# A change to a kernel

A Trainium2 kernel in raw Bass. Each change is traced through the code before it is run; then its result is given, and at the end why.

## The inputs

From the reference program:

~~~python
kernel_name = 'mk_decoder_preln_d1_seqx_r4_0ad0e3'
~~~

The reference program's inputs, by name, type and shape:

~~~text
x: float32 [8, 512, 256]
ctx_512: float32 [8, 512, 128]
L0_attn_W_qkv: float32 [768, 256]
L0_attn_b_qkv: float32 [768]
L0_attn_W_out: float32 [256, 256]
L0_attn_b_out: float32 [256]
L0_xattn_Wk: float32 [256, 256]
L0_xattn_bk: float32 [256]
L0_xattn_Wq: float32 [256, 256]
L0_xattn_bq: float32 [256]
L0_xattn_Wv: float32 [256, 256]
L0_xattn_bv: float32 [256]
L0_xattn_Wck: float32 [128, 256]
L0_xattn_bck: float32 [256]
L0_xattn_Wcq: float32 [256, 256]
L0_xattn_bcq: float32 [256]
L0_xattn_Wcv: float32 [128, 256]
L0_xattn_bcv: float32 [256]
L0_xattn_Wp: float32 [256, 256]
L0_xattn_bp: float32 [256]
L0_ffn_Wg: float32 [256, 16]
L0_ffn_w1: float32 [16, 256, 1024]
L0_ffn_w2: float32 [16, 1024, 256]
~~~

## The kernel

This version passes the check below. Parts that the changes do not touch are left out, as marked.

~~~python
from contextlib import ExitStack
import numpy as np
import concourse.bass as bass
from concourse import mybir
F32 = mybir.dt.float32
F16 = mybir.dt.float16
BF16 = mybir.dt.bfloat16
U32 = mybir.dt.uint32
ALU = mybir.AluOpType
ACT = mybir.ActivationFunctionType
AX_X = mybir.AxisListType.X
P = 128
NB, T, D, DC = 8, 512, 256, 128
H, HD = 16, 16
TT = T // P
FT = D // P
GH = 4
NG = H // GH
SLOTS = NG * TT * 2
S_UNITS = H * TT
LEAD = 12
E, CAP, F = 16, NB * T // 16, 1024
FF = F // P
STACK = 96
MROWS = STACK + 2
MSCALE = 1024.0
SM_SCALE = HD ** -0.5
P_RING = 4
# ... lines 29 to 36 stand in the diff
    def at(self, sem, k=0):
        return self.base[sem] + self.i * self.stride.get(sem, 0) + k if self.stride.get(sem, 0) \
            else self.base[sem] + k
    def batch(self, ahead=0):
        n = self.n + ahead
        if n < NB:
            return n + self.dn * self.i if self.dn else n
        b = (n - NB) // 2
        return b + (self.dn // 2) * self.i if self.dn else b
    def counts(self):
        c, run, prep, had = {}, self.kind is not None, self.nxt, self.prev is not None
# ... lines 48 to 58 left out
            c[s] = int(had)
        c["recip_stored"] = 16 * int(had)
# ... lines 61 to 79 stand in the diff
        c["zT_out"] = 2 * rt
        c["route_dve"] = ROUTE_STEPS * rt
        c["route_exp"] = c["onehot_out"] = c["index_out"] = rt
        c["scattered"] = 16 * TT * rt
# ... lines 84 to 131 stand in the diff
        cycle = {}
        for b in bodies:
# ... lines 134 to 152 left out
def need(eng, sem, value):
    if not isinstance(value, int) or value > 0:
        eng.wait_ge(sem, value)
def build(nc, a):
    blocks, total = plan()
    ctx = ExitStack()
    with ctx:
        def sb(name, shape, dt):
            return ctx.enter_context(nc.sbuf_tensor(name, shape, dt))
        def sem(name):
            return ctx.enter_context(nc.semaphore(name))
        parts_dram = nc.dram_tensor("parts_scratch", [2, 2, 2, D, T], F16).ap()
# ... lines 165 to 168 left out
        psK = ctx.enter_context(nc.psum_tensor("psK", [P, 2, 2, T], F32))
        psO = ctx.enter_context(nc.psum_tensor("psO", [P, T], F32))
        psM = ctx.enter_context(nc.psum_tensor("psM", [P, T], F32))
        X = sb("X", [P, NB, TT * D], F32)
        stack = sb("stack", [P, 2, 2, H * T], F16)
        probs = sb("probs", [P, P_RING, 2, T], F32)
        V = sb("V", [P, 2, TT, H * 2 * HD], F32)
        parts = sb("parts", [P, 2, FT, 2, T], F16)
        xn = sb("xn", [P, TT, D], F32)
        xT = sb("xT", [P, FT, T], F32)
        U = sb("U", [P, 2, T], F32)
# ... lines 180 to 185 left out
        wx = sb("wx", [P, 4, FT, D], F32)
# ... lines 187 to 190 left out
        rope_cs = shared[:, 0:1024].rearrange("p (s t) -> p s t", s=2)
        rope_x = shared[:, 1024:2048].rearrange("p (s t) -> p s t", s=2)
        rope_c = shared[:, 2048:2560]
        rope_s = shared[:, 2560:3072]
        wqkv = shared[:, 3072:4608].rearrange("p (k n) -> p k n", k=FT)
        attn_b = shared[:, 0:1024].rearrange("p (f t) -> p f t", f=FT)
        ctx_sb = shared[:, 1024:1536].rearrange("p (t c) -> p t c", t=TT)
        ctxT = shared[:, 1536:2048]
        zT = shared[:, 2048:3072].rearrange("p (f t) -> p f t", f=FT)
# ... lines 200 to 209 stand in the diff
        ident_h = sb("ident_h", [P, P], F16)
        negmax = sb("negmax", [P, 2, S_UNITS // NG], F32)
# ... lines 212 to 236 left out
        x0_in, x_in, w_in, w1_in0, cst_in = (sem(n) for n in ("x0_in", "x_in", "w_in", "w1_in0", "cst_in"))
        zeroed, rows_zero, stack_set0, stack_set1, cst_set, v_ones, misc_set = (
            sem(n) for n in ("zeroed", "rows_zero", "stack_set0", "stack_set1", "cst_set", "v_ones", "misc_set"))
# ... lines 240 to 251 left out
        def stack_of(parity, q_or_k):
            return stack[:, parity, q_or_k, :].rearrange("p (h t) -> p h t", h=H)
# ... lines 254 to 259 left out
        def _(sp):
# ... lines 261 to 273 left out
            for n in range(1, NB):
                sp.dma_start(X[:, n, :].rearrange("p (t d) -> p t d", t=TT),
                             a["x"][n].rearrange("(t p) d -> p t d", p=P)).then_inc(x_in, 16)
            sp.dma_start(wo1[:, :, :], a["W_out_T"].rearrange("(k p) n -> p k n", p=P)).then_inc(w_in, 16)
            for j, name in enumerate(("L0_xattn_Wq", "L0_xattn_Wk", "L0_xattn_Wv", "L0_xattn_Wcq")):
                sp.dma_start(wx[:, j, :, :], a[name].rearrange("(k p) n -> p k n", p=P)).then_inc(w_in, 16)
            sp.dma_start(wc[:, 0, :], a["L0_xattn_Wck"]).then_inc(w_in, 16)
            sp.dma_start(wc[:, 1, :], a["L0_xattn_Wcv"]).then_inc(w_in, 16)
            sp.dma_start(wp[:, :, :], a["L0_xattn_Wp"].rearrange("(k p) n -> p k n", p=P)).then_inc(w_in, 16)
            sp.dma_start(wg[:, :, :], a["L0_ffn_Wg"].rearrange("(k p) n -> p k n", p=P)).then_inc(w_in, 16)
            sp.wait_ge(zeroed, 1)
            for j in range(2):
                sp.dma_start(rows_dram.rearrange("(j p r) d -> j p (r d)", j=2, p=P)[j],
# ... lines 287 to 299 stand in the diff
                        prev = g == NG - 1 and b.prev and t == 1
                        if not (mine or prev):
                            continue
                        k = (1 if b.prev else 0) + g + 1 if mine else 1
                        sp.wait_ge(s["av_out"], b.at("av_out", k))
                        if mine and g == 0:
                            need(sp, s["attn_out"], b.at("attn_out", int(b.prev is not None)))
                        for i in range(GH):
                            h = GH * g + i
                            sp.dma_start(packed[HD * (h % 8):HD * (h % 8 + 1), h // 8, :],
# ... lines 310 to 316 stand in the diff
                        for ft in range(FT):
# ... lines 318 to 338 stand in the diff
                            sp.dma_start(w2_sb[c], a["L0_ffn_w2"][c].rearrange("(k p) m -> p k m", p=P)).then_inc(w2_in[c], 16)
            sp.wait_ge(s["scattered"], total["scattered"])
# ... lines 341 to 362 left out
            for n in range(NB):
                sp.wait_ge(got_used, n * TT + TT)
                sp.dma_start(a["out"][n].rearrange("(t p) d -> p t d", p=P),
                             X[:, n, :].rearrange("p (t d) -> p t d", t=TT)).then_inc(out_stored, 16)
            sp.wait_ge(out_stored, 16 * NB)
        @block.tensor
        def _(pe):
            pe.wait_ge(cst_set, 7)
            pe.wait_ge(w1_in0, 16 * 13)
            for b in stretches(pe, blocks):
# ... lines 373 to 383 stand in the diff
                            pe.wait_ge(s["stack_in"], b.at("stack_in", 128))
                        need(pe, s["max_done"], b.at("max_done", k - 1))
                        n = (qt + 1) * P if kind == "B" else T
                        out = psS[:, u % 2, 0:n]
                        mm = nc.tensor.matmul(out, stack_of(par, 0)[0:STACK, h, qt * P:(qt + 1) * P],
                                              stack_of(par, 1)[0:STACK, h, 0:n], start=True, stop=kind != "B",
                                              skip_group_check=kind == "B")
                        if kind == "B":
# ... lines 392 to 397 stand in the diff
                            pe.wait_ge(s[f"negmax_in_{g % 2}"], b.at(f"negmax_in_{g % 2}", (0, 32, 32, 64)[g]))
                        need(pe, s["exp_done"], b.at("exp_done", t - 1))
                        q0 = q_from(b.kind, kt)
                        for i in range(2):
                            h = GH * g + 2 * hp + i
                            mm = nc.tensor.matmul(psK[:, t % 2, i, q0:T],
# ... lines 404 to 406 left out
                            if b.kind == "B":
                                mm = nc.tensor.matmul(psK[:, t % 2, i, q0:q0 + P], ident_bf, mask_k, start=False,
                                                      stop=True, skip_group_check=True)
                        mm.then_inc(s["scores_k"], 1)
                    if t % 2 and (b.kind if t > 1 else b.prev):
                        mine = t > 1
# ... lines 413 to 421 left out
                        for i in range(GH):
                            mm = nc.tensor.matmul(psO[32 * i:32 * i + 32, q0:T], v_of(par)[:, kt, GH * g + i, :],
# ... lines 424 to 429 stand in the diff
                        freed = b.freed(idx - 1)
# ... lines 431 to 437 stand in the diff
                        elif name == "ctxT":
                            pe.wait_ge(s["ctx_in"], b.at("ctx_in", 16))
                            for tt in range(TT):
                                mm = nc.tensor.transpose(psM[:, tt * P:(tt + 1) * P], ctx_sb[:, tt, :], ident)
# ... lines 442 to 463 stand in the diff
                                out = psM[:, i * D:(i + 1) * D]
                                if b.nxt == "C":
                                    mm = nc.tensor.matmul(out, ctxT[:, tt * P:(tt + 1) * P], wc[:, 1, :], start=True, stop=True)
                                    continue
                                for k in range(FT):
                                    w = wqkv[:, k, 2 * D:3 * D] if b.nxt == "A" else wx[:, 2, k, :]
                                    mm = nc.tensor.matmul(out, xT[:, k, tt * P:(tt + 1) * P], w, start=k == 0, stop=k == FT - 1)
                        elif name == "negmax":
# ... lines 472 to 474 left out
                            for qt in range(TT):
                                mm = nc.tensor.transpose(mrow_ps[0:2 * GH, qt * P:(qt + 1) * P],
# ... lines 477 to 551 left out
        def _(act):
            act.wait_ge(rows_zero, 32)
            act.wait_ge(w1_in0, 16 * 13)
            for b in stretches(act, blocks):
                np_ = 1 - b.parity
                jobs = b.jobs()
                for t in range(SLOTS):
                    if b.kind:
# ... lines 560 to 562 left out
                        if t >= 4:
                            need(act, s["av_done"], b.at("av_done", k))
                        elif b.prev:
# ... lines 566 to 571 stand in the diff
                            if name == "xT":
                                need(act, s["v_out"], b.at("v_out"))
                                nc.scalar.copy(xT[:, j, :], psM[:, :]).then_inc(s["xT_out"], 1)
                            elif name == "zT":
                                nc.scalar.copy(zT[:, j, :], psM[:, :]).then_inc(s["zT_out"], 1)
                            elif name == "ctxT":
# ... lines 578 to 585 stand in the diff
                                else:
                                    if j == 0:
                                        need(act, s["parts_stored"], b.at("parts_stored"))
                                    nc.scalar.activation(parts[:, qk, ft, 0, :], psM[:, :], ACT.Identity, bias=bias
                                                         ).then_inc(s["hi_out"], 1)
                            else:
# ... lines 592 to 594 left out
                                if b.kind:
                                    before = {1: (0, 0), 2: (1, 32), 3: (0, 32), 0: (1, 64)}[g]
                                    need(act, s[f"negmax_in_{before[0]}"], b.at(f"negmax_in_{before[0]}", before[1]))
                                nc.scalar.copy(mrows[:, :], psM[0:2 * GH, 0:T // 2].bitcast(F16)
                                               ).then_inc(s["negmax_rows"], 1)
                                act.wait_ge(s["negmax_rows"], b.at("negmax_rows", k))
                                par = b.parity if j else np_
# ... lines 602 to 608 stand in the diff
                            nc.scalar.copy(parts[:, j % 2, j // 2, 0, :], rope_s).then_inc(s["hi_out"], 1)
                        if name == "logits" and slot == t:
                            act.wait_ge(s["route_dve"], b.at("route_dve", 2))
                            nc.scalar.activation(rt[:, 1, :], rt[:, 0, :], ACT.Exp).then_inc(s["route_exp"], 1)
            def out_rows(e, c):
                act.wait_ge(rowsT_done, e + 1)
                need(act, hid_done, e * 4 - 4)
                nc.scalar.copy(rowsT[c].rearrange("p m s -> p (m s)"), psR[c]).then_inc(rowsT_out, 1)
# ... lines 617 to 634 left out
        def _(dve):
            nc.vector.memset(probs[:, :, :, :], 0.0).then_inc(zeroed, 1)
            nc.vector.memset(minus_half[:, :], -0.5).then_inc(misc_set, 1)
            nc.vector.memset(filled[:, :], 0.0).then_inc(misc_set, 1)
# ... lines 639 to 645 stand in the diff
                             ).then_inc(cst_set, 1)
            dve.wait_ge(cst_set, 7)
            nc.vector.memset(stack[64:96, 0, :, :], 0.0).then_inc(stack_set0, 1)
# ... lines 649 to 657 stand in the diff
                    nc.vector.tensor_tensor(lnt[:, 0, :], mean_e, mean_o, ALU.add)
                    nc.vector.tensor_tensor(lnt[:, 1, :], mean_e, mean_o, ALU.subtract)
                    nc.vector.tensor_tensor(lnt[:, 2, :], ss_e, ss_o, ALU.add).then_inc(s["ln_step"], 1)
                    dve.wait_ge(s["ln_step"], b.at("ln_step", 3 * k - 2))
                    nc.vector.tensor_tensor(lnt[:, 3, :], lnt[:, 1, :], lnt[:, 1, :], ALU.mult).then_inc(s["ln_step"], 1)
                    nc.vector.tensor_scalar(lnt[:, 5, :], lnt[:, 0, :], 0.5, None, ALU.mult)
                    dve.wait_ge(s["ln_step"], b.at("ln_step", 3 * k - 1))
                    nc.vector.scalar_tensor_tensor(out=lnt[:, 4, :], in0=lnt[:, 3, :], scalar=D / 4.0, in1=lnt[:, 2, :],
                                                   op0=ALU.mult, op1=ALU.add).then_inc(s["ln_step"], 1)
# ... lines 667 to 687 stand in the diff
                        kind = has_s(b, later)
# ... lines 689 to 697 left out
                    if (b.kind and t in (4, 12, 20)) or (b.nxt and t == 28):
                        g = (t // 8 + 1) % NG
                        k = t // 8 + 1 if b.kind else 1
                        done = 2 * (t - 4) + 8 if b.kind else 16
                        view = negmax[:, g % 2, :].rearrange("p (h q) -> p q h", h=GH)
                        dve.wait_ge(s["max_done"], b.at("max_done", done))
# ... lines 704 to 706 left out
                        dve.wait_ge(s["negmax_hi"], b.at("negmax_hi", k))
# ... lines 708 to 758 stand in the diff
                                tt = 2 * j + i
# ... lines 760 to 764 left out
                        elif name == "out":
                            dve.wait_ge(s["jobs_done"], done)
# ... lines 767 to 774 stand in the diff
                            dve.wait_ge(s["route_dve"], b.at("route_dve", k))
                        def wide(j):
                            return rt[:, j, :].rearrange("p (t e) -> p t e", e=E)
                        def over(j):
# ... lines 779 to 790 stand in the diff
                            chain(nc.vector.tensor_tensor(wide(2), wide(1), over(2), ALU.mult), 5)
                            chain(nc.vector.tensor_reduce(rs[:, 3, :], wide(2), AX_X, ALU.max), 6)
                            chain(nc.vector.tensor_tensor(wide(3), wide(2), over(3), ALU.is_ge), 7)
                            chain(nc.vector.scalar_tensor_tensor(out=rt[:, 4, :], in0=rt[:, 3, :], scalar=-1000.0,
                                                                 in1=expert_no, op0=ALU.mult, op1=ALU.add), 8)
# ... lines 796 to 802 stand in the diff
                            chain(nc.vector.tensor_tensor(filled[:, :], psM[:, TT * E:(TT + 1) * E], filled[:, :], ALU.add), 12)
                            chain(nc.vector.tensor_tensor(wide(1), wide(0), wide(5), ALU.mult), 13)
# ... lines 805 to 829 left out
            for n in range(NB):
                dve.wait_ge(got_in[n % P_RING], 16 * TT * (n // P_RING + 1))
                for tt in range(TT):
                    xs = X[:, n, tt * D:(tt + 1) * D]
# ... lines 834 to 837 left out
        def _(pool):
            pool.wait_ge(misc_set, 2)
            pool.wait_ge(w1_in0, 16 * 13)
            def rstd_of(b, k):
                need(pool, s["ln_var"], b.at("ln_var", k))
# ... lines 843 to 858 stand in the diff
                        pool.wait_ge(s["packed_1"], b.at("packed_1", 128))
                        if b.prev == "C":
# ... lines 861 to 865 left out
                        else:
                            dst = attn[:, :, :] if b.prev == "A" else attn_b
# ... lines 868 to 884 stand in the diff
                        pool.wait_ge(s["index_out"], b.at("index_out", 1))
                        for tt in range(TT):
# ... lines 887 to 890 left out
            for c in range(2):
                pool.wait_ge(eo_stored[c], 16 * (E // 2))
            for n in range(NB):
                if n >= P_RING:
                    pool.wait_ge(got_used, TT * (n - P_RING + 1))
                for tt in range(TT):
                    nc.gpsimd.indirect_dma_start(
                        out=got[:, n % P_RING, tt * D:(tt + 1) * D], out_offset=None, in_=expert_dram[:, :],
                        in_offset=bass.IndirectOffsetOnAxis(ap=gather_from[:, n, tt:tt + 1], axis=0)
                    ).then_inc(got_in[n % P_RING], 16)
# ... lines 901 to 919 stand in the diff
    import concourse.bacc as _bacc
# ... lines 921 to 923 left out
    consts, rope = _constants()
# ... lines 925 to 940 left out
~~~

## The check

Each version is built for the chip and then run in the instruction-level simulator with its race detector on. The run must end, and the outputs must be finite and agree with the reference within bounds. A version can fail by a data race, a semaphore race, a deadlock, NaN or inf, wrong values, a read of memory that it has not written, or a refusal by the build. The simulator fills memory that was never written with NaN and refuses most reads of bytes that still belong to an earlier tile.

## Change 1, to the kernel above

~~~diff
--- before.py
+++ after.py
@@ -29,8 +29,9 @@
 NEG = -1e30
 LN_EPS = 1e-5
 class Body:
-    def __init__(self, kind, prev, nxt, parity, n, dn=0, route=False):
-        self.kind, self.prev, self.nxt, self.parity, self.route = kind, prev, nxt, parity, route
+    def __init__(self, kind, prev, nxt, nx2, n, dn=0, route=False):
+        self.kind, self.prev, self.nxt, self.nx2, self.route = kind, prev, nxt, nx2, route
+        self.parity = n % 2
         self.fin = prev if prev in ("A", "C") else None
         self.n, self.dn = n, dn
         self.base, self.stride, self.i = {}, {}, 0
@@ -61,19 +62,20 @@
         c["recip_in"] = 16 * FT * int(had)
         c["attn_mul"] = int(self.prev == "C")
         c["jobs_done"] = len(self.jobs())
-        ln = int(prep in ("A", "B"))
+        ln = int(self.nx2 in ("A", "B"))
         rt = int(self.route)
         c["bn_done"] = c["ln_var"] = c["ln_rstd"] = c["ln_out"] = ln + rt
         c["ln_step"] = 3 * (ln + rt)
         c["x_bias"] = ln
         c["xT_out"] = 2 * ln
-        c["ctx_in"] = 16 * int(prep == "C")
-        c["ctxT_out"] = int(prep == "C")
-        rope = 4 * int(prep == "A")
+        c["ctx_in"] = 16 * int(self.nx2 == "C")
+        c["ctxT_out"] = int(self.nx2 == "C")
+        rope = 4 * int(self.nx2 == "A")
         for s in ("rope_in", "rope_cos", "rope_sin", "rope_out"):
             c[s] = rope
-        c["hi_out"] = c["lo_out"] = 4 if prep else 0
-        c["parts_stored"] = 64 if prep else 0
+        c["swap_in"] = 32 * rope
+        c["hi_out"] = c["lo_out"] = 4 if self.nx2 else 0
+        c["parts_stored"] = 64 if self.nx2 else 0
         c["stack_in"] = 128 if prep else 0
         c["v_out"] = 4 if prep else 0
         c["x_out"] = 2 if self.fin else 0
@@ -84,48 +86,46 @@
         return c
     def jobs(self):
         out = []
-        if self.nxt == "A":
-            out += [(2, "xT", 0), (3, "xT", 1), (4, "proj", 0), (5, "proj", 1), (6, "rope", 0), (7, "rope", 1),
-                    (8, "proj", 2), (9, "proj", 3), (10, "rope", 2), (11, "rope", 3), (14, "v", 0), (15, "v", 1)]
-        if self.nxt == "B":
-            out += [(2, "xT", 0), (3, "xT", 1)]
-        if self.nxt == "C":
-            out += [(2, "ctxT", 0)]
-        if self.nxt in ("B", "C"):
-            out += [(4, "proj", 0), (5, "proj", 1), (6, "proj", 2), (7, "proj", 3), (9, "v", 0), (10, "v", 1)]
+        if self.nxt:
+            out += [(2, "v", 0), (4, "v", 1), (29, "negmax", 0)]
         if self.kind:
             out += [(5, "negmax", 1), (13, "negmax", 2), (21, "negmax", 3)]
-        if self.nxt:
-            out += [(29, "negmax", 0)]
+        if self.nx2 in ("A", "B"):
+            out += [(7, "xT", 0), (9, "xT", 1), (11, "proj", 0), (14, "proj", 1), (17, "proj", 2), (20, "proj", 3)]
+        if self.nx2 == "C":
+            out += [(7, "ctxT", 0), (9, "proj", 0), (11, "proj", 1), (14, "proj", 2), (17, "proj", 3)]
         if self.fin:
-            out += [(16, "out", 0), (17, "out", 1)]
+            out += [(23, "out", 0), (25, "out", 1)]
         if self.route:
-            out += [(22, "zT", 0), (23, "zT", 1), (24, "logits", 0), (27, "count", 0)]
+            out += [(19, "zT", 0), (20, "zT", 1), (22, "logits", 0), (25, "count", 0)]
         return sorted(out, key=lambda j: j[0])
     def freed(self, idx):
         if idx < 0:
-            return ("negmax_rows" if self.nxt or self.kind else "route_dve"), 0
+            return ("rope_in" if self.n < 0 else "negmax_rows" if self.kind else "route_dve"), 0
         _, name, j = self.jobs()[idx]
         if name == "proj":
-            return ("rope_in" if self.nxt == "A" else "lo_out"), j + 1
+            return ("rope_in" if self.nx2 == "A" else "lo_out"), j + 1
         if name == "negmax":
             return "negmax_rows", (j if j else 4) if self.kind else 1
         return {"xT": ("xT_out", j + 1), "ctxT": ("ctxT_out", 1), "zT": ("zT_out", j + 1), "v": ("v_out", 2 * j + 2),
-                "rope": ("rope_sin", j + 1), "out": ("x_out", j + 1), "logits": ("route_dve", 2),
+                "out": ("x_out", j + 1), "logits": ("route_dve", 2),
                 "count": ("route_dve", 12)}[name]
 ROUTE_STEPS = 20
 def plan():
     blocks = [
-        (1, [Body(None, None, "A", 1, -1)]),
-        (1, [Body("A", None, "A", 0, 0)]),
-        (3, [Body("A", "A", "A", 1, 1, 2), Body("A", "A", "A", 0, 2, 2)]),
-        (1, [Body("A", "A", "B", 1, 7)]),
-        (1, [Body("B", "A", "C", 0, 8)]),
-        (1, [Body("C", "B", "B", 1, 9)]),
-        (6, [Body("B", "C", "C", 0, 10, 2), Body("C", "B", "B", 1, 11, 2, route=True)]),
-        (1, [Body("B", "C", "C", 0, 22)]),
-        (1, [Body("C", "B", None, 1, 23, route=True)]),
-        (1, [Body(None, "C", None, 0, 24, route=True)]),
+        (1, [Body(None, None, None, "A", -2)]),
+        (1, [Body(None, None, "A", "A", -1)]),
+        (1, [Body("A", None, "A", "A", 0)]),
+        (2, [Body("A", "A", "A", "A", 1, 2), Body("A", "A", "A", "A", 2, 2)]),
+        (1, [Body("A", "A", "A", "A", 5)]),
+        (1, [Body("A", "A", "A", "B", 6)]),
+        (1, [Body("A", "A", "B", "C", 7)]),
+        (1, [Body("B", "A", "C", "B", 8)]),
+        (1, [Body("C", "B", "B", "C", 9)]),
+        (6, [Body("B", "C", "C", "B", 10, 2), Body("C", "B", "B", "C", 11, 2, route=True)]),
+        (1, [Body("B", "C", "C", None, 22)]),
+        (1, [Body("C", "B", None, None, 23, route=True)]),
+        (1, [Body(None, "C", None, None, 24, route=True)]),
     ]
     total = {}
     for times, bodies in blocks:
@@ -200,10 +200,9 @@
         bias_v = sb("bias_v", [P, 3, D], F32)
         bias_o = sb("bias_o", [P, 2, D], F32)
         bias_qk = sb("bias_qk", [P, 6, FT], F32)
-        consts = sb("consts", [P, 5 * P + TT * E], F32)
+        consts = sb("consts", [P, 4 * P + TT * E], F32)
         ident = consts[:, 0:P]
-        rot = consts[:, P:2 * P]
-        expert_no = consts[:, 5 * P:5 * P + TT * E]
+        expert_no = consts[:, 4 * P:4 * P + TT * E]
         halves = sb("halves", [P, 4, P], BF16)
         ident_bf, mask_q, mask_k, tri = (halves[:, j, :] for j in range(4))
         ones_bf = sb("ones_bf", [P, P], BF16)
@@ -287,13 +286,13 @@
                              probs[:, :, :, :].rearrange("p r h t -> p (r h t)")).then_inc(rows_zero, 16)
             for b in stretches(sp, blocks):
                 np_ = 1 - b.parity
-                last = {}
+                jobs = b.jobs()
                 for t in range(SLOTS):
-                    if t == 0 and b.nxt == "C":
+                    if t == 0 and b.nx2 == "C":
                         need(sp, s["ctxT_out"], b.at("ctxT_out"))
-                        if b.n == 8:
+                        if b.n == 7:
                             sp.wait_ge(s["lo_out"], b.at("lo_out"))
-                        sp.dma_start(ctx_sb, a["ctx"][bass.ds(b.batch(1), 1)].rearrange("o (t p) c -> p (o t) c", p=P)
+                        sp.dma_start(ctx_sb, a["ctx"][bass.ds(b.batch(2), 1)].rearrange("o (t p) c -> p (o t) c", p=P)
                                      ).then_inc(s["ctx_in"], 16)
                     for g in range(NG):
                         mine = g < NG - 1 and b.kind and t == 8 * g + 9
@@ -310,7 +309,7 @@
                                          U[32 * i:32 * i + HD, g % 2, :]).then_inc(s[f"packed_{g % 2}"], 16)
                             sp.dma_start(sums[8 * h:8 * h + 8, :],
                                          U[32 * i + HD:32 * i + HD + 1, g % 2, :]).then_inc(s[f"packed_{g % 2}"], 16)
-                    if t == 3 and b.prev:
+                    if t == 4 and b.prev:
                         sp.wait_ge(s["recip_done"], b.at("recip_done", 1))
                         sp.dma_start(recip_dram.rearrange("h (c t) -> (h c) t", c=8), recip[:, :]).then_inc(s["recip_stored"], 16)
                         sp.wait_ge(s["recip_stored"], b.at("recip_stored", 16))
@@ -318,21 +317,27 @@
                             sp.dma_start(recipB[:, ft, :],
                                          recip_dram.rearrange("(f h o) t -> f h o t", f=FT, o=1)[ft].to_broadcast([8, HD, T])
                                          ).then_inc(s["recip_in"], 16)
-                    if b.nxt:
-                        for j, at in enumerate((9, 10, 13, 14) if b.nxt == "A" else (4, 5, 6, 7)):
-                            if t == at:
-                                ft, qk = j // 2, j % 2
-                                sp.wait_ge(s["lo_out"], b.at("lo_out", j + 1))
-                                sp.dma_start(parts_dram[np_, qk, :, ft * P:(ft + 1) * P, :].rearrange("s p t -> p s t"),
-                                             parts[:, qk, ft, :, :]).then_inc(s["parts_stored"], 16)
-                        if t == (14 if b.nxt == "A" else 8):
-                            sp.wait_ge((stack_set0, stack_set1)[np_], 2)
-                            need(sp, s["parts_stored"], b.at("parts_stored", 64))
-                            for qk, slots in ((0, (0, 0, 1, 1)), (1, (0, 1, 0, 1))):
-                                for j, part in enumerate(slots):
-                                    sp.dma_start(stack_of(np_, qk)[HD * j:HD * (j + 1), :, :],
-                                                 parts_dram[np_, qk, part].rearrange("(h d) t -> d h t", d=HD)
-                                                 ).then_inc(s["stack_in"], 16)
+                    if b.nxt and t == 2:
+                        sp.wait_ge((stack_set0, stack_set1)[np_], 2)
+                        sp.wait_ge(s["parts_stored"], b.at("parts_stored"))
+                        for qk, slots in ((0, (0, 0, 1, 1)), (1, (0, 1, 0, 1))):
+                            for j, part in enumerate(slots):
+                                sp.dma_start(stack_of(np_, qk)[HD * j:HD * (j + 1), :, :],
+                                             parts_dram[np_, qk, part].rearrange("(h d) t -> d h t", d=HD)
+                                             ).then_inc(s["stack_in"], 16)
+                    for slot, name, j in jobs:
+                        if name != "proj":
+                            continue
+                        ft, qk = j // 2, j % 2
+                        if b.nx2 == "A" and t == slot:
+                            sp.wait_ge(s["rope_in"], b.at("rope_in", j + 1))
+                            need(sp, s["lo_out"], b.at("lo_out", j))
+                            for o in range(2):
+                                sp.dma_start(rope_s[o::2, :], rope_x[1 - o::2, j % 2, :]).then_inc(s["swap_in"], 16)
+                        if t == slot + (3 if b.nx2 == "A" else 1):
+                            sp.wait_ge(s["lo_out"], b.at("lo_out", j + 1))
+                            sp.dma_start(parts_dram[b.parity, qk, :, ft * P:(ft + 1) * P, :].rearrange("s p t -> p s t"),
+                                         parts[:, qk, ft, :, :]).then_inc(s["parts_stored"], 16)
                     if b.n == 23 and t == 16:
                         for c in range(2):
                             sp.dma_start(w1_sb[c], a["L0_ffn_w1"][c].rearrange("(k p) f -> p k f", p=P)).then_inc(w1_in[c], 16)
@@ -373,11 +378,11 @@
                 np_ = 1 - b.parity
                 jobs = b.jobs()
                 for t in range(SLOTS):
-                    for j in range(2):
+                    def maxima(j):
                         later, u, k = s_unit(b, t, j)
                         kind = has_s(b, later)
                         if not kind:
-                            continue
+                            return
                         par = np_ if later else b.parity
                         h, qt = u // TT, u % TT
                         if later and u == 0:
@@ -392,6 +397,7 @@
                             mm = nc.tensor.matmul(psS[:, u % 2, n - P:n], ident_bf, mask_q, start=False, stop=True,
                                                   skip_group_check=True)
                         mm.then_inc(s["scores_q"], 1)
+                    maxima(0)
                     if b.kind:
                         g, kt, hp = t // 8, t % 8 // 2, t % 2
                         if t % 8 == 0:
@@ -424,6 +430,7 @@
                                                   probs[:, (unit + i // 2) % P_RING, i % 2, q0:T],
                                                   start=kt == 0, stop=kt == TT - 1, skip_group_check=True)
                         mm.then_inc(s["av_done"], 1)
+                    maxima(1)
                     for idx, (slot, name, j) in enumerate(jobs):
                         if slot != t:
                             continue
@@ -431,7 +438,7 @@
                         need(pe, s[freed[0]], b.at(*freed))
                         if name == "xT" or name == "zT":
                             route = name == "zT"
-                            ln_no = int(b.nxt in ("A", "B")) + 1 if route else 1
+                            ln_no = int(b.nx2 in ("A", "B")) + 1 if route else 1
                             pe.wait_ge(s["ln_out"], b.at("ln_out", ln_no))
                             for tt in range(TT):
                                 mm = nc.tensor.transpose(psM[:, tt * P:(tt + 1) * P], xn[:, tt, j * P:(j + 1) * P], ident)
@@ -442,22 +449,20 @@
                         elif name == "proj":
                             ft, qk = j // 2, j % 2
                             if j == 0:
-                                pe.wait_ge(w_in, 16 * 9) if b.nxt != "A" else None
-                                if b.nxt != "C":
+                                if b.nx2 != "A":
+                                    pe.wait_ge(w_in, 16 * 9)
+                                if b.nx2 != "C":
                                     pe.wait_ge(s["xT_out"], b.at("xT_out", 2))
-                            if b.nxt == "C" and qk == 1:
+                            if b.nx2 == "C" and qk == 1:
                                 pe.wait_ge(s["ctxT_out"], b.at("ctxT_out", 1))
                                 mm = nc.tensor.matmul(psM[:, :], wc[:, 0, ft * P:(ft + 1) * P], ctxT, start=True, stop=True)
                             else:
                                 for k in range(FT):
-                                    if b.nxt == "A":
+                                    if b.nx2 == "A":
                                         w = wqkv[:, k, qk * D + ft * P:qk * D + (ft + 1) * P]
                                     else:
-                                        w = wx[:, 3 if b.nxt == "C" else qk, k, ft * P:(ft + 1) * P]
+                                        w = wx[:, 3 if b.nx2 == "C" else qk, k, ft * P:(ft + 1) * P]
                                     mm = nc.tensor.matmul(psM[:, :], w, xT[:, k, :], start=k == 0, stop=k == FT - 1)
-                        elif name == "rope":
-                            pe.wait_ge(s["rope_in"], b.at("rope_in", j + 1))
-                            mm = nc.tensor.matmul(psM[:, :], rot, rope_x[:, j % 2, :], start=True, stop=True)
                         elif name == "v":
                             for i in range(2):
                                 tt = 2 * j + i
@@ -566,6 +571,20 @@
                             need(act, s["av_done"], b.at("av_done", t // 2))
                         nc.scalar.activation(probs[:, t % P_RING, :, q0:T], psK[:, t % 2, :, q0:T], ACT.Exp,
                                              scale=SM_SCALE).then_inc(s["exp_done"], 1)
+                    for g in range(NG):
+                        mine = g < NG - 1 and b.kind and t == 8 * g + 9
+                        prev = g == NG - 1 and b.prev and t == 1
+                        if mine or prev:
+                            k = int(b.prev is not None) + 4 * (g + 1) if mine else 1
+                            act.wait_ge(s["av_done"], b.at("av_done", k))
+                            if prev:
+                                used = b.at("packed_1")
+                            elif g % 2:
+                                used = b.at("packed_1", 128 if b.prev else 0)
+                            else:
+                                used = b.at("packed_0", 64 * g)
+                            need(act, s[f"packed_{g % 2}"], used)
+                            nc.scalar.copy(U[:, g % 2, :], psO[:, :]).then_inc(s["av_out"], 1)
                     for idx, (slot, name, j) in enumerate(jobs):
                         if slot == t and name in ("xT", "zT", "ctxT", "proj", "negmax"):
                             act.wait_ge(s["jobs_done"], b.at("jobs_done", idx + 1))
@@ -578,8 +597,8 @@
                                 nc.scalar.copy(ctxT, psM[:, :]).then_inc(s["ctxT_out"], 1)
                             elif name == "proj":
                                 ft, qk = j // 2, j % 2
-                                bias = bias_qk[:, 2 * "ABC".index(b.nxt) + qk, ft:ft + 1]
-                                if b.nxt == "A":
+                                bias = bias_qk[:, 2 * "ABC".index(b.nx2) + qk, ft:ft + 1]
+                                if b.nx2 == "A":
                                     need(act, s["rope_out"], b.at("rope_out", j - 1))
                                     nc.scalar.activation(rope_x[:, j % 2, :], psM[:, :], ACT.Identity, bias=bias
                                                          ).then_inc(s["rope_in"], 1)
@@ -602,7 +621,7 @@
                                 for part in range(2):
                                     act.dma_start(stack_of(par, 0)[STACK + part:STACK + part + 1, GH * g:GH * (g + 1), :],
                                                   mrows[GH * part:GH * (part + 1), :]).then_inc(s[f"negmax_in_{g % 2}"], 16)
-                        if name == "rope" and slot == t - 1:
+                        if name == "proj" and b.nx2 == "A" and t == slot + 2:
                             act.wait_ge(s["rope_out"], b.at("rope_out", j + 1))
                             if j == 0:
                                 need(act, s["parts_stored"], b.at("parts_stored"))
@@ -639,7 +658,7 @@
             dve.wait_ge(cst_in, 16)
             nc.vector.tensor_copy(ident_bf, ident).then_inc(cst_set, 1)
             nc.vector.tensor_copy(ident_h[:, :], ident).then_inc(cst_set, 1)
-            for j, dst in ((2, mask_q), (3, mask_k), (4, tri)):
+            for j, dst in ((1, mask_q), (2, mask_k), (3, tri)):
                 nc.vector.tensor_copy(dst, consts[:, j * P:(j + 1) * P]).then_inc(cst_set, 1)
             nc.vector.memset(ones_bf[:, :], 1.0).then_inc(cst_set, 1)
             nc.vector.memset(V[:, :, :, :].rearrange("p a k (h c) -> p (a k) h c", h=H)[:, :, :, HD:2 * HD], 1.0
@@ -649,9 +668,10 @@
             nc.vector.memset(stack[96:98, 0, 1, :], MSCALE).then_inc(stack_set0, 1)
             dve.wait_ge(w1_in0, 16 * 13)
             def layernorm(b, batch, t, first, k):
-                if t == first:
-                    for tt in range(TT):
+                if t in (first, first + 1):
+                    for tt in range(2 * (t - first), 2 * (t - first) + 2):
                         o = nc.vector.bn_stats(stats[:, tt, :], X[:, bass.ds(batch, 1), tt * D:(tt + 1) * D].rearrange("p o d -> p (o d)"))
+                if t == first + 1:
                     o.then_inc(s["bn_done"], 1)
                     need(dve, s["bn_done"], b.at("bn_done", k))
                     mean_e, ss_e, mean_o, ss_o = (stats[:, :, c] for c in (1, 2, 4, 5))
@@ -667,21 +687,23 @@
                     dve.wait_ge(s["ln_step"], b.at("ln_step", 3 * k))
                     nc.vector.tensor_scalar(lnt[:, 6, :], lnt[:, 4, :], 1.0 / D, LN_EPS, ALU.mult, ALU.add
                                             ).then_inc(s["ln_var"], 1)
-                if t == first + 1:
+                if t in (first + 2, first + 3):
                     dve.wait_ge(s["ln_rstd"], b.at("ln_rstd", k))
                     need(dve, s["scattered"], b.at("scattered"))
-                    for tt in range(TT):
+                    need(dve, s["xT_out"], b.at("xT_out", 2 * (k - 1)))
+                    for tt in range(2 * (t - first) - 4, 2 * (t - first) - 2):
                         o = nc.vector.tensor_scalar(xn[:, tt, :], X[:, bass.ds(batch, 1), tt * D:(tt + 1) * D].rearrange("p o d -> p (o d)"),
                                                     lnt[:, 5, tt:tt + 1], rstd[:, tt:tt + 1], ALU.subtract, ALU.mult)
+                if t == first + 3:
                     o.then_inc(s["ln_out"], 1)
             for b in stretches(dve, blocks):
                 np_ = 1 - b.parity
                 jobs = b.jobs()
-                ln = int(b.nxt in ("A", "B"))
+                ln = int(b.nx2 in ("A", "B"))
                 for t in range(SLOTS):
-                    if b.nxt == "B" and t == 0:
+                    if b.nx2 == "B" and t == 3:
                         need(dve, s["x_out"], b.at("x_out"))
-                    if b.route and t == 20:
+                    if b.route and t == 12:
                         need(dve, s["x_out"], b.at("x_out", 2 if b.fin else 0))
                     for j in range(2):
                         later, u, k = s_unit(b, t, j)
@@ -708,51 +730,29 @@
                         nc.vector.scalar_tensor_tensor(out=mparts[:, :, 1, :], in0=view, scalar=1.0 / MSCALE,
                                                        in1=mparts[:, :, 0, :], op0=ALU.mult, op1=ALU.subtract
                                                        ).then_inc(s["negmax_split"], 1)
-                    for g in range(NG):
-                        mine = g < NG - 1 and b.kind and t == 8 * g + 9
-                        prev = g == NG - 1 and b.prev and t == 1
-                        if mine or prev:
-                            k = int(b.prev is not None) + 4 * (g + 1) if mine else 1
-                            dve.wait_ge(s["av_done"], b.at("av_done", k))
-                            if prev:
-                                used = b.at("packed_1")
-                            elif g % 2:
-                                used = b.at("packed_1", 128 if b.prev else 0)
-                            else:
-                                used = b.at("packed_0", 64 * g)
-                            need(dve, s[f"packed_{g % 2}"], used)
-                            nc.vector.tensor_copy(U[:, g % 2, :], psO[:, :]).then_inc(s["av_out"], 1)
-                    if t == 3 and b.prev:
+                    if t == 4 and b.prev:
                         dve.wait_ge(s["packed_0"], b.at("packed_0"))
                         dve.wait_ge(s["packed_1"], b.at("packed_1", 128))
                         need(dve, s["recip_stored"], b.at("recip_stored"))
                         nc.vector.reciprocal(recip[:, :], sums[:, :]).then_inc(s["recip_done"], 1)
-                    if ln and t in (0, 1):
-                        if b.nxt == "A" and t == 0:
-                            dve.wait_ge(*((x0_in, 16) if b.n < 0 else (x_in, 16 * (NB - 1))))
-                        layernorm(b, b.batch(1), t, 0, 1)
-                    if b.n == -1 and t == 2:
+                    if ln and t in range(3, 7):
+                        if b.nx2 == "A" and t == 3:
+                            dve.wait_ge(*((x0_in, 16) if b.n == -2 else (x_in, 16 * (NB - 1))))
+                        layernorm(b, b.batch(2), t, 3, 1)
+                    if b.n == -2 and t == 7:
                         nc.vector.memset(stack[64:96, 1, :, :], 0.0).then_inc(stack_set1, 1)
                         nc.vector.memset(stack[96:98, 1, 1, :], MSCALE).then_inc(stack_set1, 1)
                     for idx, (slot, name, j) in enumerate(jobs):
                         if slot != t:
                             continue
                         done = b.at("jobs_done", idx + 1)
-                        if name == "proj" and b.nxt != "A":
+                        if name == "proj" and b.nx2 != "A":
                             ft, qk = j // 2, j % 2
                             dve.wait_ge(s["hi_out"], b.at("hi_out", j + 1))
                             nc.vector.scalar_tensor_tensor(
                                 out=parts[:, qk, ft, 1, :], in0=psM[:, :],
-                                scalar=bias_qk[:, 2 * "ABC".index(b.nxt) + qk, ft:ft + 1], in1=parts[:, qk, ft, 0, :],
+                                scalar=bias_qk[:, 2 * "ABC".index(b.nx2) + qk, ft:ft + 1], in1=parts[:, qk, ft, 0, :],
                                 op0=ALU.add, op1=ALU.subtract).then_inc(s["lo_out"], 1)
-                        elif name == "rope":
-                            dve.wait_ge(s["jobs_done"], done)
-                            need(dve, s["lo_out"], b.at("lo_out", j))
-                            nc.vector.tensor_tensor(rope_s, psM[:, :], rope_cs[:, 1, :], ALU.mult
-                                                    ).then_inc(s["rope_sin"], 1)
-                            dve.wait_ge(s["rope_sin"], b.at("rope_sin", j + 1))
-                            dve.wait_ge(s["rope_cos"], b.at("rope_cos", j + 1))
-                            nc.vector.tensor_tensor(rope_s, rope_s, rope_c, ALU.add).then_inc(s["rope_out"], 1)
                         elif name == "v":
                             dve.wait_ge(s["jobs_done"], done)
                             for i in range(2):
@@ -767,8 +767,12 @@
                             need(dve, s["x_bias"], b.at("x_bias", 0))
                             xs = X[:, bass.ds(b.batch(-1), 1), 2 * j * D:2 * (j + 1) * D].rearrange("p o d -> p (o d)")
                             nc.vector.tensor_tensor(xs, psM[:, :], xs, ALU.add).then_inc(s["x_out"], 1)
+                    for slot, name, j in jobs:
+                        if name == "proj" and b.nx2 == "A" and t == slot + 2:
+                            dve.wait_ge(s["rope_sin"], b.at("rope_sin", j + 1))
+                            nc.vector.tensor_tensor(rope_s, rope_s, rope_c, ALU.add).then_inc(s["rope_out"], 1)
                     if b.route:
-                        layernorm(b, b.batch(-1) if b.kind is None else b.batch(-2), t, 20, ln + 1)
+                        layernorm(b, b.batch(-1) if b.kind is None else b.batch(-2), t, 12, ln + 1)
                         step = [2 * 0]
                         def chain(ins, k):
                             ins.then_inc(s["route_dve"], 1)
@@ -779,12 +783,12 @@
                             return rs[:, j, :, None].to_broadcast([P, TT, E])
                         gb = b.batch(-1) if b.kind is None else b.batch(-2)
                         idx = [i for i, job in enumerate(jobs) if job[1] == "logits"][0]
-                        if t == 24:
+                        if t == 22:
                             dve.wait_ge(s["jobs_done"], b.at("jobs_done", idx + 1))
                             logits = psM[:, 0:TT * E].rearrange("p (t e) -> p t e", e=E)
                             chain(nc.vector.tensor_reduce(rs[:, 0, :], logits, AX_X, ALU.max), 1)
                             chain(nc.vector.tensor_tensor(wide(0), logits, over(0), ALU.subtract), 2)
-                        if t == 25:
+                        if t == 23:
                             dve.wait_ge(s["route_exp"], b.at("route_exp", 1))
                             chain(nc.vector.tensor_reduce(rs[:, 1, :], wide(1), AX_X, ALU.add), 3)
                             chain(nc.vector.reciprocal(rs[:, 2, :], rs[:, 1, :]), 4)
@@ -796,7 +800,7 @@
                             chain(nc.vector.tensor_reduce(rs[:, 4, :], wide(4), AX_X, ALU.min), 9)
                             chain(nc.vector.tensor_tensor(wide(5), wide(4), over(4), ALU.is_equal), 10)
                             nc.vector.tensor_copy(onehot[:, :], rt[:, 5, :]).then_inc(s["onehot_out"], 1)
-                        if t == 27:
+                        if t == 25:
                             dve.wait_ge(s["jobs_done"], b.at("jobs_done", idx + 2))
                             before = psM[:, 0:TT * E].rearrange("p (t e) -> p t e", e=E)
                             chain(nc.vector.tensor_tensor(wide(0), before, filled[:, None, :].to_broadcast([P, TT, E]), ALU.add), 11)
@@ -843,16 +847,16 @@
                 nc.gpsimd.tensor_tensor(rstd[:, :], lnt[:, 6, :], minus_half[:, :], ALU.pow).then_inc(s["ln_rstd"], 1)
             for b in stretches(pool, blocks):
                 jobs = b.jobs()
-                ln = int(b.nxt in ("A", "B"))
+                ln = int(b.nx2 in ("A", "B"))
                 for t in range(SLOTS):
-                    if ln and t == 0:
+                    if ln and t == 4:
                         rstd_of(b, 1)
-                    if ln and t == 3:
+                    if ln and t == 7:
                         need(pool, s["ln_out"], b.at("ln_out", 1))
-                        xs = X[:, bass.ds(b.batch(1), 1), :].rearrange("p o (t d) -> p (o t) d", t=TT)
-                        bo = bias_o[:, 0 if b.nxt == "A" else 1, None, :].to_broadcast([P, TT, D])
+                        xs = X[:, bass.ds(b.batch(2), 1), :].rearrange("p o (t d) -> p (o t) d", t=TT)
+                        bo = bias_o[:, 0 if b.nx2 == "A" else 1, None, :].to_broadcast([P, TT, D])
                         nc.gpsimd.tensor_tensor(xs, xs, bo, ALU.add).then_inc(s["x_bias"], 1)
-                    if t == 4 and b.prev:
+                    if t == 5 and b.prev:
                         pool.wait_ge(s["recip_in"], b.at("recip_in", 16 * FT))
                         need(pool, s["x_out"], b.at("x_out"))
                         pool.wait_ge(s["packed_0"], b.at("packed_0"))
@@ -868,17 +872,21 @@
                             nc.gpsimd.tensor_tensor(dst, packed[:, :, :], recipB[:, :, :], ALU.mult
                                                     ).then_inc(s["attn_out"], 1)
                     for slot, name, j in jobs:
-                        if name == "rope":
-                            if slot == t + 1:
+                        if name == "proj" and b.nx2 == "A":
+                            if t == slot + 1:
                                 pool.wait_ge(s["rope_in"], b.at("rope_in", j + 1))
                                 need(pool, s["rope_out"], b.at("rope_out", j))
                                 nc.gpsimd.tensor_tensor(rope_c, rope_x[:, j % 2, :], rope_cs[:, 0, :], ALU.mult
                                                         ).then_inc(s["rope_cos"], 1)
-                            if slot == t:
+                                pool.wait_ge(s["rope_cos"], b.at("rope_cos", j + 1))
+                                pool.wait_ge(s["swap_in"], b.at("swap_in", 32 * (j + 1)))
+                                nc.gpsimd.tensor_tensor(rope_s, rope_s, rope_cs[:, 1, :], ALU.mult
+                                                        ).then_inc(s["rope_sin"], 1)
+                            if t == slot + 2:
                                 pool.wait_ge(s["hi_out"], b.at("hi_out", j + 1))
                                 nc.gpsimd.tensor_tensor(parts[:, j % 2, j // 2, 1, :], rope_s, parts[:, j % 2, j // 2, 0, :],
                                                         ALU.subtract).then_inc(s["lo_out"], 1)
-                    if b.route and t == 20:
+                    if b.route and t == 13:
                         rstd_of(b, ln + 1)
                     if b.route and t == 28:
                         pool.wait_ge(rows_zero, 32)
@@ -901,19 +909,16 @@
 def _constants():
     i = np.arange(P)
     ident = np.eye(P, dtype=np.float32)
-    rot = np.zeros((P, P), np.float32)
-    rot[i[1::2], i[0::2]] = -1.0
-    rot[i[0::2], i[1::2]] = 1.0
     mask_q = np.where(i[None, :] > i[:, None], np.float32(NEG), np.float32(0))
     mask_k = np.ascontiguousarray(mask_q.T)
     before = (i[:, None] < i[None, :]).astype(np.float32)
     number = np.tile(np.arange(E, dtype=np.float32), (P, TT))
-    consts = np.concatenate([ident, rot, mask_q, mask_k, before, number], axis=1)
+    consts = np.concatenate([ident, mask_q, mask_k, before, number], axis=1)
     half = HD // 2
     theta = (np.float32(1.0) / np.float32(10000.0) ** (np.arange(half, dtype=np.float32) / np.float32(half)))
     freqs = np.arange(T, dtype=np.float32)[:, None] * theta[None, :].astype(np.float32)
     col = (i % HD) // 2
-    rope = np.stack([np.cos(freqs)[:, col].T, np.sin(freqs)[:, col].T]).astype(np.float32)
+    rope = np.stack([np.cos(freqs)[:, col].T, np.sin(freqs)[:, col].T * np.where(i % 2, 1, -1)[:, None]]).astype(np.float32)
     return consts, np.ascontiguousarray(rope)
 def kernel(**inputs):
     import numpy as _np
~~~

### Trace

1. The diff in order.
- `Body` gains `nx2`; `parity = n % 2`.
- `counts`: LN, xT, ctx, rope and parts counts move from `prep` to `nx2`; new `swap_in` of 32 per rope item.
- `jobs`/`freed`: new slots for psM users. `v` goes to 2 and 4, `out` to 23 and 25, `zT` to 19 and 20, `logits` to 22, `count` to 25.
- `plan`: a body with n=-2 is added and loop trips change.
- `consts` loses `rot`.
- SP: ctx load two ahead, reciprocal at t=4, stack load at t=2, swap DMAs from `rope_x` to `rope_s`, stores to `parts_dram[b.parity]`.
- PE: `maxima(1)` after AV; the rope matmul is gone.
- ACT: takes the psO to `U` copy; hi copy at slot+2.
- DVE: LN spread over four slots, route LN from t=12, rope add at slot+2.
- Pool: rstd at 4 and 13, bias at 7, attention multiply at 5, rope multiplies at slot+1.
- `_constants`: the sine is signed.

2. Plan. The trips give n=-2, -1, 0, then 1,2,3,4, then 5 to 9, then 10 to 21, 22, 23, 24. `batch(2)` gives 0 at n=-2, 7 at n=5, B batch 0 at n=6, and 7 at n=20 (12 gives 2, plus i=5). C at n=21 gives batch 7. Every item is prepared once. Python's -1 % 2 is 1, so body -1 keeps its parity.

3. parts_dram. Body n stores into `[n%2]`, and body n+1 reads `[np_]`, the same half, after `sp.wait_ge(s["parts_stored"], b.at("parts_stored"))`. The base holds all 64 of the earlier body. Can body n's store overtake body n-1's read of that half? PE in body n-1 waits `stack_in` 128 before the first later maximum. Body n's `lo_out` follows a later `jobs_done`, so the store comes after that wait.

4. Stack overwrite at t=2. Body n-1's score matmuls read `stack[np_]`. Does SP know they are done? At t=1 with `b.prev`, SP waits `av_out` k=1. ACT raised it after `av_done` of the AV that PE issued after every score matmul of body n-1. The Trainium skill's TensorE page has matmuls completing in program order. With no `prev` there were no such reads. The fill of rows 64 to 97 is covered by `stack_set0` or `stack_set1`, whose second memset runs in body -2.

5. xT. In body 0, `v` at 2 and 4 reads the xT made in body -1, and `xT` at 7 replaces it. ACT waits only the base of `v_out`, but also `jobs_done` of the transpose, which PE completes after both v jobs. The read precedes the overwrite.

6. Rope. Item j: ACT raises `rope_in` j+1; SP waits it and `lo_out` j before overwriting `rope_s`. Pool's lo pass waits `hi_out`, so both old readers are finished. Pool waits both swaps, `32 * (j + 1)`, before multiplying. DVE waits `rope_sin`, whose increment follows the in-queue `rope_cos` wait. ACT reuses `rope_x` for j=2 only after `rope_out` 1. Sign: an even row receives its odd partner times -sin, an odd row its even partner times +sin, as the old `rot` gave. The partition stride of 2 sits in dim 0 of a DMA, not of a compute operand.

7. Aliases in `shared`. `ctx_sb` overlaps `rope_x`; the last rope is in body 5, and body 7 waits the full `lo_out`. `attn_b` overlaps `rope_cs` and is first written in body 9. `zT` overlaps `rope_c` and `rope_s` and starts in body 11. Whether anything later writes over wqkv is in left-out lines.

8. psM chain. Body -2 begins with base 0; body -1 begins with `rope_in` 4; kind bodies begin after `negmax_rows`, since slot 29 is last; body 24 begins after `route_dve`. Inside a body each job waits its predecessor's reader.

9. U copy on ACT. At t=9 the exp is issued before the wait on `av_done` 4 (or 5), so PE's AV is not starved. The new copy reads psO in F32 and writes SBUF, which is legal. PE's wait before reusing psO lies in left-out lines.

10. LN and `xn`. Prepared LN runs at 3 to 6; the rstd on Pool at 4 matches `ln_var` from DVE at 4. Old readers of `xn` are covered by `xT_out` and `scattered`. Route LN runs at 12 to 15, Pool at 13, `zT` at 19.

11. Which value does route LN wait for on X? The line is `if b.route and t == 12:` followed by `need(dve, s["x_out"], b.at("x_out", 2 if b.fin else 0))`. In body 11, `prev` is B, so `fin` is None and the base is enough: batch 0 was finished in body 10. Body 23 is the same.

12. Body 24 is `Body(None, "C", None, None, 24, route=True)`, so `fin` is "C" and `c["x_out"]` is 2. Its jobs are zT 19, zT 20, logits 22, out 23, out 25, count 25. At t=12 DVE waits for base+2. The increments of `x_out` come from DVE itself: `nc.vector.tensor_tensor(xs, psM[:, :], xs, ALU.add).then_inc(s["x_out"], 1)`, in the `out` branch at t=23 and t=25. The old slots were out 16 and 17 with the wait at 20, which was behind them. Now the wait stands 11 and 13 slots ahead of what would satisfy it, in one queue.

13. Can another source lift it? `x_out` is counted at 2 per body with `fin`, and all earlier ones are in the base. The printed code has no other increment. PE would also stand at zT, slot 19, waiting on `ln_out` that DVE cannot reach, so `out` at 23 is not even issued. The cycle does not depend on timing.

14. Finding. Bodies -2 to 23 trace without a fault in the printed lines. Body 24 stops DVE at t=12 for ever, with PE, Pool and ACT stuck behind it. The certain failure forecast is a deadlock; a race in an earlier body, through left-out lines, is only a remote alternative.

Verdict before the run: it deadlocks (chance of passing: 3 in 100).

### Result

The version deadlocked.

~~~text
DeadlockException: Deadlock detected!
simulate(): machine quiescent with 30 timeline(s) still parked — deadlock:
  core 0 I-1037: parked on SemWait { wait: SyncWait { sync_type: semaphore, id: 144, ant_name: Some("scattered"), wait_mode: sem_ge_imm, wait_value: Some(512), wait_reg: None }, receive_overhead_ns: 0 }
  core 0 I-13293: parked on SemWait { wait: SyncWait { sync_type: semaphore, id: 138, ant_name: Some("x_out"), wait_mode: sem_ge_imm, wait_value: Some(32), wait_reg: None }, receive_overhead_ns: 7 }
  core 0 I-13928: parked on SemWait { wait: SyncWait { sync_type: semaphore, id: 120, ant_name: Some("ln_var"), wait_mode: sem_ge_imm, wait_value: Some(24), wait_reg: None }, receive_overhead_ns: 35 }
[cut]
~~~

## Trying a fix

Step 12 found it: `x_out` 32 is body 24's base 30 plus 2, which starves Pool's `ln_var` 24 and SP's `scattered` 512. The message is cut afterwards. Earlier `out` slots also make `idx + 2` name `count` again.

~~~diff
--- before.py
+++ after.py
@@ -96,5 +96,5 @@
             out += [(7, "ctxT", 0), (9, "proj", 0), (11, "proj", 1), (14, "proj", 2), (17, "proj", 3)]
         if self.fin:
-            out += [(23, "out", 0), (25, "out", 1)]
+            out += [(8, "out", 0), (10, "out", 1)] if self.route else [(23, "out", 0), (25, "out", 1)]
         if self.route:
             out += [(19, "zT", 0), (20, "zT", 1), (22, "logits", 0), (25, "count", 0)]
~~~

Only body 24 has both `fin` and `route`. Its two `out` jobs now follow Pool's multiply at t=5 and precede the wait at t=12; `freed` and the job counts follow the new order, so no total changes. The left-out PE branch for `out` likely waits `attn_out`, already raised by then. A race that the deadlock hid, or an alias in left-out lines, is the remaining risk. Chance of passing: 85 in 100.

The patched version passed the check.

The run confirms that earlier `out` slots in body 24 end the deadlock; the patched version was not run on a chip. The patch cures the fault and gives up only the drain body's late `out` slots. The restored meaning of `idx + 2` follows from the code, not from a run that tested it alone; looking up `count` by name would mend that place too. The forecast's `attn_out` wait in PE is a guess at left-out lines.

## Why change 1 failed

The rule comes from the code: an engine's queue cannot pass a wait that only its own later instruction meets. In the kernel before the change, `out` stood at 16 and 17 and the route wait at 20, so the slot order alone protected the wait. The same order kept `out` from standing between `logits` and `count`, which the job arithmetic relied on. A chip would hang too, by the same code; not run.

The trace in hindsight. Steps 11 to 13 decided it: they separated body 24 from bodies 11 and 23 by `fin`, then set the wait against the slots of its increments. Step 12 listed the drain body's jobs in their new order but did not carry it into `b.at("jobs_done", idx + 2)`, which by that order named the first `out` instead of `count`; the deadlock came first.

Step 7 on wqkv and step 9 on PE's reuse of psO rested on left-out lines and said so.

To carry over. When a schedule moves a wait earlier in an engine's stream, or moves the increment it needs later, find who raises the awaited count in every kind of body, the drain body above all, and check that an increment made by the same engine still comes before the wait. Where a wait counts jobs by position, check that the new order leaves that position naming the same job.
